# A change to a kernel

A Trainium2 kernel in raw Bass. Each change is traced through the code before it is run; then its result is given, and at the end why.

## The inputs

From the reference program:

~~~python
kernel_name = 'mk_vit_tower_cls_d1_tok_img1024_r4_bb9454'
~~~

The reference program's inputs, by name, type and shape:

~~~text
x: float32 [32, 3, 256, 256]
cls_tok: float32 [1, 1, 256]
L0_tok_scharr: float32 [2, 1, 3, 3]
L0_attn_w_qkv: float32 [256, 768]
L0_attn_b_qkv: float32 [768]
L0_attn_w_out: float32 [256, 256]
L0_attn_b_out: float32 [256]
L0_ffn_clip_x: float32 [1]
L0_ffn_clip_down: float32 [1]
L0_ffn_w_gate: float32 [704, 256]
L0_ffn_w_up: float32 [704, 256]
L0_ffn_w_down: float32 [256, 704]
~~~

## The kernel

This version passes the check below. Parts that the changes do not touch are left out, as marked.

~~~python
import concourse.bass as bass
from concourse import mybir
from contextlib import ExitStack
import numpy as np
B, CH, IMG, D = 32, 3, 256, 256
T = IMG + 1
H, HD = 16, 16
I = 704
P = 128
QT = IMG // P
KC = D // P
KT = 3
KW = P
KFIRST = [0, KW, T - KW]
KEYS = [KW] * KT
Q0 = [0] + [KW * k - 1 for k in range(1, KT)]
QN = [IMG - q for q in Q0]
QAT = [sum(QN[:k]) for k in range(KT)]
QEND = QAT[-1] + QN[-1]
Q_SLOT, K_SLOT = (0, 1, 2, 0, 1, 0), (0, 0, 0, 1, 1, 2)
NS = len(Q_SLOT)
SR = NS * HD
S1, S0 = 0, T
SD = S0 + 1 - (S1 + P + 1)
GB, GR = 8, IMG // 8
GK = GR + 2
GRAY = (0.2989, 0.587, 0.114)
EPS = 1e-5
NEG = -1e30
QMAX = 127.0
MAGIC = 1.5 * 2.0 ** 23
IT = (I + P - 1) // P
IW = [min(P, I - P * k) for k in range(IT)]
TB = 512
NB = B * IMG // TB
C_ID, C_MS, C_SEL = 0, P, 2 * P
C_BAND = C_SEL + 2 * P
C_END = C_BAND + 3 * GR
def gst_row(dx, i):
    return GR * dx + i if i < GR else 3 * GR + 2 * dx + i - GR
# ... lines 41 to 54 left out
def head_at(i):
    return 8 * (i % 2) + i // 2
def vit_tower(nc, x, cls_tok, scharr, w_qkv, b_qkv, w_out, b_out, clip_x, clip_down,
              w_gate, w_up, w_down, table, out):
    fp32, bf16 = mybir.dt.float32, mybir.dt.bfloat16
    ALU, ACT, AX = mybir.AluOpType, mybir.ActivationFunctionType, mybir.AxisListType
    gray_dram = nc.dram_tensor("gray_dram", [IMG + 2, IMG + 2], fp32, kind="Internal").ap()
    ctx = ExitStack()
    with ctx:
        def sb(name, shape, dt=fp32):
            return ctx.enter_context(nc.sbuf_tensor(name, shape, dt))
        def sem(name):
            return ctx.enter_context(nc.semaphore(name))
# ... lines 68 to 74 left out
        one = sb("one", [P, P])
# ... lines 76 to 89 left out
        wdT = qst_[:, 0:IT, :]
# ... lines 91 to 95 left out
        def sb(name, shape, dt=fp32):
            return attention.enter_context(nc.sbuf_tensor(name, shape, dt))
# ... lines 98 to 145 left out
        def pb(name, shape):
            return attention.enter_context(nc.psum_tensor(name, shape, fp32))
        SX = pb("SX", [P, 2, 512])
        ST = pb("ST", [P, 2, 512])
        G = pb("G", [P, 2, 512])
        M = [pb(f"M{i}", [P, 512]) for i in range(2)]
# ... lines 152 to 203 left out
        LN = 7
        XS = 4
        def wait(eng, s, b, per, k):
            if isinstance(b, int):
                if 0 <= b < B:
                    eng.wait_ge(s, b * per + k)
            else:
                eng.wait_ge(s, b * per + k)
        def wait2(eng, s, b, par, per):
            if not isinstance(b, int):
                eng.wait_ge(s[par], (b - par) * (per // 2) + per)
            elif 0 <= b < B:
                eng.wait_ge(s[par], per * (b // 2 + 1))
        def valid(b):
            return not isinstance(b, int) or 0 <= b < B
        LAST = 6
        HEAD, TAIL = 8, B - 2
        def pipeline(eng, step, head=HEAD, tail=TAIL, end=B + LAST):
            for n in range(head):
                step(n, n % 2)
            with eng.Fori(head // 2, tail // 2) as pair:
                for par in range(2):
                    step(pair * 2 + par, par)
            for n in range(tail, end):
                step(n, n % 2)
        def rows2(b):
            return slice(2 * b, 2 * b + 2) if isinstance(b, int) else bass.ds(b * 2, 2)
        def row_of(b, t):
            return slice(2 * b + t, 2 * b + t + 1) if isinstance(b, int) else bass.ds(b * 2 + t, 1)
        w_loaded = sem("w_loaded")
        w_step = sem("w_step")
        w_pe, w_copied = sem("w_pe"), sem("w_copied")
        TW = [(w, k) for w in range(2) for k in range(IT)] + [(2, k) for k in range(KC)]
        def w_ready(w, k):
            return w * (1 + 2 * 2 + 2 * IT) + (1 + 2 * 2 if w < 2 else 1 + 2) + 2 * (k + 1)
        W_READY = w_ready(2, KC - 1) + KC
        FIN = B + LAST - 1
        N_CONST, N_WO, N_INIT = 25, 10, 5 + 2 * (2 + KT - 1)
# ... lines 242 to 244 left out
            def const(dst, src, slow=False):
                sp.dma_start(dst, src, allow_slow_non_contiguous=slow).then_inc(s_const, 16)
# ... lines 247 to 284 left out
            def load_x(b, par):
                src = xv[b] if isinstance(b, int) else xv[bass.ds(b, 1)].rearrange("o p c t w -> (o p) c t w")
                for c in range(CH):
                    sp.dma_start(xin[par][:, c, :, :], src[:, c]).then_inc(x_loaded[par], 16)
            load_x(0, 0)
            def max_rows(b, par, half_):
                if valid(b):
                    wait(sp, msplit, b, 2, half_ + 1)
                    sp.dma_start(qst[par][SR:SR + 2, 8 * half_:8 * half_ + 8, :], mpart[half_][:, :]
                                 ).then_inc(m_loaded[half_], 16)
            def step(n, par):
                bW, bC, bP, bS, bT, bO = n - 1, n - 2, n - 3, n - 4, n - 5, n - 6
                odd = 1 - par
                max_rows(bT, odd, 1)
                if valid(bO):
                    wait(sp, den_moved, bO, 64, 64)
                    for j in range(4):
                        sp.dma_start(yun[32 * j + HD:32 * j + 2 * HD, 0:4:2, :], yun[32 * j:32 * j + HD, 1:4:2, :]
                                     ).then_inc(y_moved, 16)
                    wait(sp, rec_done, bO, 1, 1)
                    wait(sp, rec_spread, bO - 1, 1, 1)
                    sp.dma_start(rec[:, :], den[:, :]).then_inc(rec_moved, 16)
                if valid(bW):
                    wait(sp, gray_step, bW, 2, 2)
                    wait(sp, gst_loaded, bC, 96, 96)
                    for t in range(QT):
                        sp.dma_start(gray_dram[1 + P * t:1 + P * t + P, 1:1 + IMG],
                                     gray[:, t, :]).then_inc(gray_saved, 16)
                if valid(n + 1):
                    wait(sp, gray_step, bW, 2, 2)
                    load_x(n + 1, odd)
                if valid(bW):
                    wait(sp, gray_saved, bW, 32, 32)
                    wait(sp, conv_done, bC, 2, 2)
                    for dx in range(3):
                        for row, k, at in ((0, GR, GR * dx), (GR, 2, 3 * GR + 2 * dx)):
                            src = bass.AP(gray_dram.tensor, dx + row * (IMG + 2),
                                          [[IMG + 2, k], [GR * (IMG + 2), GB], [1, IMG]])
                            sp.dma_start(gst[at:at + k, :, :], src).then_inc(gst_loaded, 16)
                max_rows(bS, par, 0)
                if valid(bS):
                    wait(sp, v_last, bS, 1, 1)
                    wait(sp, pv_done, bT - 1, 4, 4)
                    sp.dma_start(vaug[par][KW - 1:KW, KT - 1, :, 0:HD], vlast[:, :].rearrange("p (h d) -> p h d", d=HD)
                                 ).then_inc(v_placed[par], 16)
                if valid(bP):
                    wait(sp, sT_done, bT, 8, 8)
                    wait(sp, k_low, bP, 1, 1)
                    for s, i in enumerate(K_SLOT):
                        sp.dma_start(kst[odd][s:SR:NS, :, :], kpart[:, i, :, :]).then_inc(kst_loaded[odd], 16)
                if valid(bP):
                    wait(sp, q_low, bP, 1, 1)
                    for s, i in enumerate(Q_SLOT):
                        sp.dma_start(qst[odd][s:SR:NS, :, :], qpart[:, i, :, :]).then_inc(qst_loaded[odd], 16)
                if valid(bT):
                    wait(sp, yun_ready, bT, 2, 2)
                    for j in range(4):
                        sp.dma_start(den[32 * j:32 * j + 32, :], yun[32 * j + HD:32 * j + HD + 1, :, :]
                                     ).then_inc(den_moved, 16)
                if isinstance(n, int) and n == B + 1:
                    for src, dst in ((w_gate, wraw[0]), (w_up, wraw[1])):
                        sp.dma_start(dst[:, 0:IT - 1, :], src[0:P * (IT - 1)].rearrange("(k p) d -> p k d", p=P)
                                     ).then_inc(w_loaded, 16)
                        sp.dma_start(dst[0:IW[-1], IT - 1, :], src[P * (IT - 1):I]).then_inc(w_loaded, 16)
                if isinstance(n, int) and n == B + 2:
                    sp.dma_start(wraw[2][:, :, :], w_down.rearrange("(k p) i -> p k i", p=P)).then_inc(w_loaded, 16)
                    for i, c in enumerate((clip_x, clip_down)):
                        sp.dma_start(clip[:, i:i + 1], c.rearrange("(o n) -> o n", o=1).broadcast_to([P, 1])
                                     ).then_inc(w_loaded, 16)
# ... lines 354 to 357 left out
            def fill(dst, value):
                nc.gpsimd.memset(dst, value).then_inc(s_init, 1)
                count[0] += 1
                pool.wait_ge(s_init, count[0])
# ... lines 362 to 373 left out
            def select(b, g):
                if valid(b):
                    wait(pool, ticked, b - 1, 4, g + 1)
                    wait(pool, exp_done, b, 8, 2 * g + 2)
                    nc.gpsimd.tensor_tensor(tick[:, g, :], half[:, :], half[:, :], ALU.add).then_inc(ticked, 1)
                    p = prob[:, g % 2, :, 0:2 * IMG].rearrange("p j (k q) -> p j k q", k=2)[:, :, :, 0:P - 1]
                    nc.gpsimd.affine_select(p, p, [[0, 4], [-1, 2], [1, P - 1]], ALU.is_ge, 0.0, base=1,
                                            channel_multiplier=-1).then_inc(sel_done, 1)
            def step(n, par):
                bC, bP, bS, bT, bO = n - 2, n - 3, n - 4, n - 5, n - 6
                select(bT, 1)
                if valid(bS):
                    wait(pool, v_first, bS, 2, 1)
                    row = vcls[:, :].rearrange("p (h d) -> p h d", d=HD)
                    unit = one[0:1, 0:HD].rearrange("p (o d) -> p o d", o=1).broadcast_to([1, H, HD])
                    nc.gpsimd.tensor_tensor(vaug[par][0:1, 0, :, 0:HD], row, unit, ALU.mult).then_inc(v_ready, 1)
                if valid(bP):
                    wait(pool, kx_ready, bP, 4, 4)
                    wait(pool, k_low, bP - 1, 1, 1)
                    nc.gpsimd.tensor_tensor(kr[:, :, 1:T], kx[:, :, 1:T], kpart[:, 0, :, 1:T], ALU.subtract
                                            ).then_inc(k_rest, 1)
                select(bT, 2)
                if valid(bP):
                    wait(pool, k_mid, bP, 1, 1)
                    nc.gpsimd.tensor_tensor(kpart[:, 2, :, 1:T], kr[:, :, 1:T], kpart[:, 1, :, 1:T], ALU.subtract
                                            ).then_inc(k_low, 1)
                    wait(pool, qx_ready, bP, 4, 4)
                    wait(pool, q_low, bP - 1, 1, 1)
                    nc.gpsimd.tensor_tensor(qr[:, :, :], qx[:, :, :], qpart[:, 0, :, :], ALU.subtract
                                            ).then_inc(q_rest, 1)
                if valid(bC):
                    wait(pool, ln1, bC, LN, LN)
                    wait(pool, xhat_done, bC - 1, 2, 2)
                    nc.gpsimd.tensor_tensor(rs1[:, :], ve1[:, :], half[:, :], ALU.pow).then_inc(rs1_step, 1)
                    nc.gpsimd.tensor_tensor(nmean[:, :], ag1[:, :, 0], minus[:, :], ALU.mult).then_inc(rs1_step, 1)
                    wait(pool, rs1_step, bC, 2, 2)
                    nc.gpsimd.tensor_tensor(nb1[:, :], nmean[:, :], rs1[:, :], ALU.mult).then_inc(rs1_done, 1)
                select(bT, 3)
                if valid(bP):
                    wait(pool, q_mid, bP, 1, 1)
                    nc.gpsimd.tensor_tensor(qpart[:, 2, :, :], qr[:, :, :], qpart[:, 1, :, :], ALU.subtract
                                            ).then_inc(q_low, 1)
                select(bS, 0)
                if valid(bO):
                    wait(pool, ln2, bO, LN, LN)
                    wait(pool, x2_step, bO - 1, XS, XS)
                    nc.gpsimd.tensor_tensor(rstd2[:, rows2(bO)], ve2[:, :], half[:, :], ALU.pow
                                            ).then_inc(rs2_done, 1)
                if valid(n):
                    wait(pool, gray_scaled, n, 3, 3)
                    wait(pool, gray_saved, n - 1, 32, 32)
                    src = lambda c: xin[par][:, c, :, :]
                    nc.gpsimd.tensor_tensor(gray[:, :, :], src(0), src(1), ALU.add).then_inc(gray_step, 1)
                    wait(pool, gray_step, n, 2, 1)
                    nc.gpsimd.tensor_tensor(gray[:, :, :], gray[:, :, :], src(2), ALU.add).then_inc(gray_step, 1)
# ... lines 429 to 469 left out
                def absolute(t):
                    if valid(bC):
                        wait(act, conv_done, bC, 2, t + 1)
                        wait(act, ln1, bC - 1, LN, 2 * t + 1)
                        nc.scalar.activation(habs[:, t, :, :], M[1][:, :].rearrange("p (f w) -> p f w", f=2),
                                             ACT.Abs, scale=0.5).then_inc(abs_done, 1)
                def unnormalised(k):
                    if valid(bT):
                        wait(act, pv_done, bT, 4, 2 * k + 2)
                        if k == 0:
                            wait(act, yn_done, bT - 1, 1, 1)
                        nc.scalar.copy(yun[:, 2 * k:2 * k + 2, :], G[:, k, :].rearrange("p (g t) -> p g t", g=2)
                                       ).then_inc(yun_ready, 1)
# ... lines 483 to 538 left out
        def _(dve):
# ... lines 540 to 609 left out
            def split(b, half_):
                if valid(b):
                    wait(dve, mT_done, b, 2, half_ + 1)
                    wait(dve, m_loaded[half_], b - 1, 16, 16)
                    nc.vector.tensor_copy(mpart[half_][:, :], M[1][0:H, 0:IMG]).then_inc(msplit, 1)
            bo2 = bo_row[:, :].rearrange("p (o d) -> p o d", o=1).broadcast_to([P, QT, D])
            def edge_tile(b, t):
                if valid(b):
                    wait(dve, abs_done, b, 2, t + 1)
                    if t == 0:
                        wait(dve, xhat_done, b - 1, 2, 2)
                        wait(dve, edge_saved, b - 1, 1, 1)
                    nc.vector.tensor_tensor(edge[:, t, :], habs[:, t, 0, :], habs[:, t, 1, :], ALU.add
                                            ).then_inc(ln1, 1)
                    wait(dve, ln1, b, LN, 2 * t + 1)
                    nc.vector.bn_stats(st1[:, t, :], edge[:, t, :]).then_inc(ln1, 1)
            def edge_stats(b):
                if valid(b):
                    wait(dve, ln1, b, LN, 4)
                    wait(dve, rs1_done, b - 1, 1, 1)
                    nc.vector.tensor_reduce(seen1[:, :], half[:, :], AX.X, ALU.max)
                    for t in range(QT):
                        nc.vector.bn_aggr(ag1[:, t, :], st1[:, t, :]).then_inc(ln1, 1)
                    wait(dve, ln1, b, LN, 6)
                    nc.vector.tensor_scalar(ve1[:, :], ag1[:, :, 1], EPS, None, ALU.add).then_inc(ln1, 1)
            def edge_kept(b):
                if valid(b):
                    wait(dve, ln1, b, LN, 3)
                    nc.vector.tensor_tensor(h2[:, rows2(b), :], edge[:, :, :], bo2, ALU.add).then_inc(edge_saved, 1)
# ... lines 639 to 653 left out
            def go(ins):
                ins.then_inc(w_step, 1)
                w_steps[0] += 1
                dve.wait_ge(w_step, w_steps[0])
# ... lines 658 to 677 left out
            def step(n, par):
# ... lines 679 to 713 left out
                if valid(bP):
# ... lines 715 to 717 left out
                    wait2(dve, v_placed, bP - 1, par, 16)
                    nc.vector.tensor_tensor(vlast[:, :], M[1][0:1, 0:D], bv_row[0:1, :], ALU.add).then_inc(v_last, 1)
                    for k in range(QT):
                        nc.vector.tensor_tensor(va[:, k, :, 0:HD],
# ... lines 722 to 725 left out
                if valid(bO):
# ... lines 727 to 732 left out
                    nc.vector.tensor_reduce(colmax[:, rows2(bO)], x2[:, :, :], AX.X, ALU.max,
                                            apply_absolute_value=True)
                    nc.vector.tensor_reduce(mean2[:, rows2(bO)], ag2[:, :, 0:1], AX.X, ALU.max).then_inc(x2_step, 2)
                if isinstance(n, int) and n == FIN - 1:
                    dve.wait_ge(w_loaded, 16 * 7)
# ... lines 738 to 740 left out
        def _(pe):
# ... lines 742 to 769 left out
            def turn(tiles):
                for i in tiles:
                    w, k = TW[i]
                    pe.wait_ge(w_step, w_ready(w, k))
                    if i >= 2:
                        pe.wait_ge(w_copied, i - 1)
# ... lines 776 to 785 left out
                    last.then_inc(w_pe, 1)
            def step(n, par):
                bC, bP, bS, bT, bO = n - 2, n - 3, n - 4, n - 5, n - 6
                odd = 1 - par
# ... lines 790 to 903 left out
                def spread_rec():
                    if valid(bO):
                        wait(pe, rec_moved, bO, 16, 16)
                        wait(pe, yun_ready, bO, 2, 2)
                        for c in range(KC):
                            last = mm(G[:, 1, IMG * c:IMG * c + IMG], tab[0:H, C_SEL + P * c:C_SEL + P * c + P],
                                      rec[:, :], start=True, stop=True)
                        last.then_inc(rec_spread, 1)
# ... lines 912 to 972 left out
        def sb(name, shape, dt=fp32):
            return ctx.enter_context(nc.sbuf_tensor(name, shape, dt))
        h_dram = nc.dram_tensor("h_dram", [NB, P, IT, TB], fp32, kind="Internal").ap()
        TT = TB // P
        NR = NB - 4
        sd_row = sb("sd_row", [P, D])
# ... lines 979 to 981 left out
        asc = sb("asc", [P, 2])
        ainv = sb("ainv", [P, 2])
        gsc, usc, hsc = sb("gsc", [P, IT]), sb("usc", [P, IT]), sb("hsc", [P, IT])
        nbias = sb("nbias", [P, B * QT])
        NC = B
        hcls = sb("hcls", [NC, D])
        cst2 = sb("cst2", [NC, 8])
        ccls = sb("ccls", [NC, D])
        pmax = sb("pmax", [P, NB + 1, IT])
        xn = [w[:, 0:TT, :] for w in wraw[0:2]]
        xqT = [sb(f"xqT{i}", [P, KC, TB], bf16) for i in range(2)]
        silu = sb("silu", [P, 2, TB])
        hb = [sb(f"hb{i}", [P, IT, TB]) for i in range(2)]
        hkept = [sb(f"hkept{i}", [P, IT, TB]) for i in range(NB - NR)]
        hq = [sb(f"hq{i}", [P, IT, TB], bf16) for i in range(2)]
        xqTc = sb("xqTc", [P, KC, NC], bf16)
        hbc, hqc = sb("hbc", [P, IT, NC]), sb("hqc", [P, IT, NC], bf16)
        oy = xn
        XP = ctx.enter_context(nc.psum_tensor("XP", [P, 2, 512], fp32))
        GU = [ctx.enter_context(nc.psum_tensor(f"GU{i}", [P, 2, 512], fp32)) for i in range(3)]
        c_step, c_pe, c_pool, c_act = sem("c_step"), sem("c_pe"), sem("c_pool"), sem("c_act")
# ... lines 1003 to 1007 left out
        gu_done, silu_done = sem("gu_done"), sem("silu_done")
        prod_done = sem("prod_done")
        pmax_done = sem("pmax_done")
        h_saved = [sem(f"h_saved{i}") for i in range(2)]
        h_loaded = [sem(f"h_loaded{i}") for i in range(2)]
        hscaled = sem("hscaled")
        hq_ready = sem("hq_ready")
        down_done = sem("down_done")
        oscaled = sem("oscaled")
        oy_ready = sem("oy_ready")
        o_saved = [sem(f"o_saved{i}") for i in range(2)]
        oc_saved = sem("oc_saved")
        def waitb(eng, s, b, per, k):
            if not isinstance(b, int) or 0 <= b < NB:
                eng.wait_ge(s, b * per + k)
        def on(b):
            return not isinstance(b, int) or 0 <= b < NB
        def pipe(eng, step):
            for n in range(NB + 2):
                step(n, n % 2)
        def pipe2(eng, step):
            pipeline(eng, step, NB - NR + 2, NB - 2, NB + 2)
        def at2(m):
            return (m + NR) % NB if isinstance(m, int) else m - (NB - NR)
        def h_of(b, par):
            return hkept[b - NR] if isinstance(b, int) and b >= NR else hb[par]
        def parts(b):
            d = h_dram[b] if isinstance(b, int) else h_dram[bass.ds(b, 1)].rearrange("o p k t -> (o p) k t")
            return (d[:, 0:IT - 1, :], slice(0, P), slice(0, IT - 1)), \
                (d[0:IW[-1], IT - 1:IT, :], slice(0, IW[-1]), slice(IT - 1, IT))
        def tile_of(b, t, w):
            return slice((b * TT + t) * w, (b * TT + t + 1) * w) if isinstance(b, int) else \
                bass.ds((b * TT + t) * w, w)
# ... lines 1041 to 1043 left out
        def _(sp):
            def save(n, par):
                b = n - 2
                if on(b) and h_of(b, par) is hb[par]:
                    waitb(sp, prod_done, b, IT, IT)
                    for d, ps, ks in parts(b):
                        sp.dma_start(d, hb[par][ps, ks, :]).then_inc(h_saved[par], 16)
            pipe(sp, save)
            for i in range(2):
                sp.wait_ge(h_saved[i], 32 * (NR // 2))
            sp.wait_ge(pmax_done, NR)
            def fetch(m, par):
                if on(m) and not (isinstance(m, int) and m < NB - NR):
                    if not (isinstance(m, int) and m < NB - NR + 2):
                        waitb(sp, hq_ready, m - 2, 1, 1)
                    for d, ps, ks in parts(at2(m)):
                        sp.dma_start(hb[par][ps, ks, :], d).then_inc(h_loaded[par], 16)
            for m in range(NB - NR, NB - NR + 2):
                fetch(m, m % 2)
            def load(n, par):
                if not (isinstance(n, int) and n < NB - NR + 2):
                    fetch(n, par)
                m = n - 2
                if on(m):
                    b = at2(m)
                    waitb(sp, oy_ready, m, 1, 1)
                    for i in range(2):
                        img = b * 2 + i
                        dst = out[img] if isinstance(b, int) else \
                            out[bass.ds(img, 1)].rearrange("o t d -> (o t) d")
                        sp.dma_start(dst[1:T].rearrange("(t p) d -> p t d", p=P),
                                     oy[par][:, QT * i:QT * i + QT, :]).then_inc(o_saved[par], 16)
            pipe2(sp, load)
            sp.wait_ge(c_step, 21)
            sp.dma_start(out[:, 0, :], hcls[:, :]).then_inc(oc_saved, 16)
            for i in range(2):
                sp.wait_ge(o_saved[i], 32 * (NB // 2))
            sp.wait_ge(oc_saved, 16)
        @block.gpsimd
        def _(pool):
            pool.wait_ge(c_step, 5)
            nc.gpsimd.tensor_tensor(cst2[:, 7:8], cst2[:, 7:8], half[0:NC, 0:1], ALU.pow).then_inc(c_pool, 1)
            pool.wait_ge(c_step, 9)
            nc.gpsimd.partition_all_reduce(gmx[:, 0:1], amx[:, 0:1], P, bass.bass_isa.ReduceOp.max).then_inc(c_pool, 1)
            pool.wait_ge(c_step, 14)
            def quantise(n, par):
                if on(n):
                    waitb(pool, xnorm, n, TT, TT)
                    nc.gpsimd.tensor_scalar(xn[par][:, :, :], xn[par][:, :, :], ainv[:, 0:1], MAGIC,
                                            ALU.mult, ALU.add).then_inc(xquant, 1)
                    waitb(pool, xquant, n, 2, 1)
                    nc.gpsimd.tensor_scalar(xn[par][:, :, :], xn[par][:, :, :], MAGIC + QMAX, MAGIC - QMAX - 1,
                                            ALU.min, ALU.max).then_inc(xquant, 1)
            pipe(pool, quantise)
            pool.wait_ge(c_step, 17)
            nc.gpsimd.partition_all_reduce(gmx[:, 1:2], amx[:, 1:2], P, bass.bass_isa.ReduceOp.max).then_inc(c_pool, 1)
            def add(n, par):
                if on(n - 2):
                    b = at2(n - 2)
                    waitb(pool, oscaled, n - 2, 2, 2)
                    o = oy[par][:, :, :].rearrange("p t d -> p (t d)")
                    rows = slice(b * TT * D, (b + 1) * TT * D) if isinstance(b, int) else \
                        bass.ds(b * (TT * D), TT * D)
                    nc.gpsimd.tensor_tensor(o, o, h2f[:, rows], ALU.add).then_inc(oy_ready, 1)
            pipe2(pool, add)
        @block.scalar
        def _(act):
            nc.scalar.activation(sg[:, :], clip[:, :], ACT.Exp, scale=-1.0).then_inc(sig_act, 1)
            act.wait_ge(c_pe, 3)
            nc.scalar.activation(xqTc[:, :, :], XP[:, 0, 0:KC * NC].rearrange("p (c t) -> p c t", c=KC),
                                 ACT.Copy, bias=-MAGIC).then_inc(c_act, 1)
            act.wait_ge(c_pe, 4)
            for k in range(IT):
                last = nc.scalar.activation(silu[0:IW[k], 0, NC * k:NC * k + NC], GU[0][0:IW[k], 0, NC * k:NC * k + NC],
                                            ACT.Silu, scale=gsc[0:IW[k], k:k + 1])
            last.then_inc(c_act, 1)
            def first(n, par):
                bT, bG = n - 1, n - 2
                if on(n):
                    waitb(act, xq_t, n - 2, 1, 1)
                    if isinstance(n, int) and n == 0:
                        act.wait_ge(c_step, 7)
                    for t in range(TT):
                        i = tile_of(n, t, 1)
                        nc.scalar.activation(xn[par][:, t, :], h2f[:, tile_of(n, t, D)], ACT.Identity,
                                             bias=nbias[:, i], scale=rstd2[:, i]).then_inc(xnorm, 1)
                if on(bG):
                    for k in range(IT):
                        waitb(act, gu_done, bG, IT, k + 1)
                        if k >= 2:
                            waitb(act, prod_done, bG, IT, k - 1)
                        else:
                            waitb(act, prod_done, bG - 1, IT, IT - 1 + k)
                        nc.scalar.activation(silu[0:IW[k], k % 2, :], GU[k % 3][0:IW[k], 0, :], ACT.Silu,
                                             scale=gsc[0:IW[k], k:k + 1]).then_inc(silu_done, 1)
                if on(bT):
                    waitb(act, xq_t, bT, 1, 1)
                    waitb(act, gu_done, bT - 2, IT, IT)
                    nc.scalar.activation(xqT[1 - par][:, :, :], XP[:, :, :], ACT.Copy, bias=-MAGIC
                                         ).then_inc(xqT_ready, 1)
            pipe(act, first)
            act.wait_ge(c_step, 20)
            for k in range(IT):
                last = nc.scalar.activation(hqc[0:IW[k], k, :], hbc[0:IW[k], k, :], ACT.Copy, bias=-MAGIC)
            last.then_inc(c_act, 1)
            def second(n, par):
                m = n - 1
                if on(m):
                    h = h_of(at2(m), 1 - par)
                    waitb(act, hscaled, m, IT + 1, IT + 1)
                    waitb(act, down_done, m - 2, 2, 2)
                    nc.scalar.activation(hq[1 - par][:, 0:IT - 1, :], h[:, 0:IT - 1, :], ACT.Copy, bias=-MAGIC)
                    nc.scalar.activation(hq[1 - par][0:IW[-1], IT - 1, :], h[0:IW[-1], IT - 1, :],
                                         ACT.Copy, bias=-MAGIC).then_inc(hq_ready, 1)
            pipe2(act, second)
        @block.vector
        def _(dve):
            steps = {w_step: W_READY, c_step: 0}
            def go(s, ins):
                ins.then_inc(s, 1)
                steps[s] += 1
                dve.wait_ge(s, steps[s])
# ... lines 1166 to 1169 left out
            go(c_step, nc.vector.memset(pmax[:, :, IT - 1:IT], 0.0))
            dve.wait_ge(c_pe, 1)
            go(c_step, nc.vector.tensor_copy(hcls[:, :], GU[2][0:NC, 0, 0:D]))
            go(c_step, nc.vector.bn_stats(cst2[:, 0:6], hcls[:, :]))
            go(c_step, nc.vector.bn_aggr(cst2[:, 6:8], cst2[:, 0:6]))
            go(c_step, nc.vector.tensor_scalar(cst2[:, 7:8], cst2[:, 7:8], EPS, None, ALU.add))
            dve.wait_ge(c_pe, 2)
            nc.vector.tensor_copy(sd_row[:, :], GU[2][:, 1, 0:D]).then_inc(sd_copied, 1)
            dve.wait_ge(c_pool, 1)
            go(c_step, nc.vector.tensor_scalar(ccls[:, :], hcls[:, :], cst2[:, 6:7], cst2[:, 7:8],
# ... lines 1180 to 1195 left out
            go(c_step, nc.vector.tensor_scalar(ccls[:, :], ccls[:, :], MAGIC + QMAX, MAGIC - QMAX - 1,
                                               ALU.min, ALU.max))
            dve.wait_ge(c_act, 2)
            for k in range(IT):
                last = nc.vector.tensor_tensor(hbc[0:IW[k], k, :], silu[0:IW[k], 0, NC * k:NC * k + NC],
# ... lines 1201 to 1206 left out
            def first(n, par):
                b = n - 2
                if on(b):
                    h = h_of(b, par)
                    for k in range(IT):
                        waitb(dve, silu_done, b, IT, k + 1)
                        if k == 0:
                            if not isinstance(b, int):
                                dve.wait_ge(h_saved[par], (b - par) * 16)
                            elif 2 <= b < NR:
                                dve.wait_ge(h_saved[par], 32 * (b // 2))
                        nc.vector.tensor_tensor(h[0:IW[k], k, :], silu[0:IW[k], k % 2, :],
                                                GU[k % 3][0:IW[k], 1, :], ALU.mult).then_inc(prod_done, 1)
                        if k == 2:
                            waitb(dve, prod_done, b, IT, 3)
                            nc.vector.tensor_reduce(pmax[:, b:b + 1, 0:3], h[:, 0:3, :], AX.X, ALU.max,
                                                    apply_absolute_value=True)
                    waitb(dve, prod_done, b, IT, IT)
                    nc.vector.tensor_reduce(pmax[0:IW[-1], b:b + 1, IT - 1:IT], h[0:IW[-1], IT - 1:IT, :], AX.X,
                                            ALU.max, apply_absolute_value=True)
                    nc.vector.tensor_reduce(pmax[:, b:b + 1, 3:IT - 1], h[:, 3:IT - 1, :], AX.X,
                                            ALU.max, apply_absolute_value=True).then_inc(pmax_done, 1)
            pipe(dve, first)
            dve.wait_ge(pmax_done, NB)
            go(w_step, nc.vector.tensor_reduce(hsc[:, :], pmax[:, :, :].rearrange("p b k -> p k b"), AX.X, ALU.max))
            nc.vector.tensor_tensor(hsc[:, 0:IT - 1], hsc[:, 0:IT - 1], usc[:, 0:IT - 1], ALU.mult)
# ... lines 1233 to 1237 left out
            go(w_step, nc.vector.reciprocal(ainv[:, 1:2], asc[:, 1:2]))
            nc.vector.tensor_scalar(hsc[0:IW[-1], IT - 1:IT], usc[0:IW[-1], IT - 1:IT], ainv[0:IW[-1], 1:2],
                                    None, ALU.mult)
            go(w_step, nc.vector.tensor_scalar(hsc[:, 0:IT - 1], usc[:, 0:IT - 1], ainv[:, 1:2], None, ALU.mult))
            go(c_step, nc.vector.tensor_scalar(sd_row[:, :], sd_row[:, :], asc[:, 1:2], None, ALU.mult))
            for k in range(IT):
                last = nc.vector.tensor_scalar(hbc[0:IW[k], k, :], hbc[0:IW[k], k, :], hsc[0:IW[k], k:k + 1],
                                               MAGIC, ALU.mult, ALU.add)
            go(c_step, last)
            for k in range(IT):
                last = nc.vector.tensor_scalar(hbc[0:IW[k], k, :], hbc[0:IW[k], k, :], MAGIC + QMAX,
                                               MAGIC - QMAX - 1, ALU.min, ALU.max)
            go(c_step, last)
            dve.wait_ge(c_pe, 5)
            go(w_step, nc.vector.tensor_tensor(ccls[:, :], XP[0:NC, 0, 0:D], sd_row[0:NC, :], ALU.mult))
            go(c_step, nc.vector.tensor_tensor(hcls[:, :], hcls[:, :], ccls[:, :], ALU.add))
            def second(n, par):
                m = n - 1
                if on(m):
                    h = h_of(at2(m), 1 - par)
                    if not isinstance(m, int):
                        dve.wait_ge(h_loaded[1 - par], (m - (1 - par)) * 16 - (NB - NR) * 16 + 32)
                    elif m >= NB - NR:
                        dve.wait_ge(h_loaded[1 - par], 32 * ((m - (NB - NR)) // 2 + 1))
                    for k in range(IT):
                        v = h[0:IW[k], k, :]
                        nc.vector.tensor_scalar(v, v, hsc[0:IW[k], k:k + 1], MAGIC, ALU.mult, ALU.add
                                                ).then_inc(hscaled, 1)
                    waitb(dve, hscaled, m, IT + 1, IT)
                    for v in (h[0:IW[-1], IT - 1, :], h[:, 0:IT - 1, :]):
                        last = nc.vector.tensor_scalar(v, v, MAGIC + QMAX, MAGIC - QMAX - 1, ALU.min, ALU.max)
                    last.then_inc(hscaled, 1)
                m = n - 2
                if on(m):
                    if not isinstance(m, int):
                        dve.wait_ge(o_saved[par], (m - par) * 16)
                    elif m >= 2:
                        dve.wait_ge(o_saved[par], 32 * (m // 2))
                    for i in range(2):
                        waitb(dve, down_done, m, 2, i + 1)
                        nc.vector.tensor_tensor(oy[par][:, 2 * i:2 * i + 2, :],
                                                GU[i][:, par, :].rearrange("p (t d) -> p t d", t=2),
                                                sd_row2[:, :, :], ALU.mult).then_inc(oscaled, 1)
            sd_row2 = sd_row[:, :].rearrange("p (o d) -> p o d", o=1).broadcast_to([P, 2, D])
            pipe2(dve, second)
        @block.tensor
        def _(pe):
            mm = nc.tensor.matmul
            mm(GU[2][0:NC, 0, 0:D], one[0:1, 0:NC], crow[0:1, 3, :], start=True, stop=True).then_inc(c_pe, 1)
            for k in range(KC):
                last = mm(GU[2][:, 1, P * k:P * k + P], one[:, :], sdiag[:, k, :], start=True, stop=True)
            last.then_inc(c_pe, 1)
            pe.wait_ge(c_step, 14)
            for c in range(KC):
                last = nc.tensor.transpose(XP[:, 0, NC * c:NC * c + NC], ccls[:, P * c:P * c + P], ident[0:NC, 0:NC])
            last.then_inc(c_pe, 1)
            pe.wait_ge(c_act, 1)
            def gate_up(k, g, u, x):
                for o, w in ((g, wgT), (u, wuT)):
                    for c in range(KC):
                        last = mm(o, w[:, c, P * k:P * k + IW[k]], x[:, c, :], start=c == 0, stop=c == KC - 1)
                return last
            for k in range(IT):
                last = gate_up(k, GU[0][0:IW[k], 0, NC * k:NC * k + NC], GU[1][0:IW[k], 0, NC * k:NC * k + NC], xqTc)
            last.then_inc(c_pe, 1)
            pe.wait_ge(c_step, 15)
            def first(n, par):
                bT, bG = n - 1, n - 2
                if on(bG):
                    waitb(pe, xqT_ready, bG, 1, 1)
                    for k in range(IT):
                        if k >= 3:
                            waitb(pe, prod_done, bG, IT, k - 2)
                        else:
                            waitb(pe, prod_done, bG - 1, IT, IT - 2 + k)
                        gate_up(k, GU[k % 3][0:IW[k], 0, :], GU[k % 3][0:IW[k], 1, :], xqT[par]).then_inc(gu_done, 1)
                if on(bT):
                    waitb(pe, xquant, bT, 2, 2)
                    waitb(pe, xqT_ready, bT - 1, 1, 1)
                    for c in range(KC):
                        for t in range(TT):
                            last = nc.tensor.transpose(XP[:, c, P * t:P * t + P],
                                                       xn[1 - par][:, t, P * c:P * c + P], ident)
                    last.then_inc(xq_t, 1)
            pe.wait_ge(sd_copied, 1)
            pipe(pe, first)
            pe.wait_ge(c_act, 3)
            for k in range(IT):
                last = mm(XP[0:NC, 0, 0:D], hqc[0:IW[k], k, :], wdT[0:IW[k], k, :], start=k == 0, stop=k == IT - 1)
            last.then_inc(c_pe, 1)
            def second(n, par):
                b = n - 2
                if on(b):
                    waitb(pe, hq_ready, b, 1, 1)
                    for i in range(2):
                        waitb(pe, oscaled, b - 2, 2, i + 1)
                        for t in range(2):
                            for k in range(IT):
                                tok = P * (2 * i + t)
                                last = mm(GU[i][:, par, D * t:D * t + D], hq[par][0:IW[k], k, tok:tok + P],
                                          wdT[0:IW[k], k, :], start=k == 0, stop=k == IT - 1)
                        last.then_inc(down_done, 1)
            pipe2(pe, second)
def kernel(x, cls_tok, L0_tok_scharr, L0_attn_w_qkv, L0_attn_b_qkv, L0_attn_w_out, L0_attn_b_out,
           L0_ffn_clip_x, L0_ffn_clip_down, L0_ffn_w_gate, L0_ffn_w_up, L0_ffn_w_down):
    import concourse.bacc as bacc
    from concourse.bass_utils import run_bass_kernel_spmd
    given = dict(x=x, cls_tok=cls_tok, scharr=L0_tok_scharr, w_qkv=L0_attn_w_qkv, b_qkv=L0_attn_b_qkv,
                 w_out=L0_attn_w_out, b_out=L0_attn_b_out, clip_x=L0_ffn_clip_x, clip_down=L0_ffn_clip_down,
                 w_gate=L0_ffn_w_gate, w_up=L0_ffn_w_up, w_down=L0_ffn_w_down, table=shape_constants())
    nc = bacc.Bacc("TRN2", target_bir_lowering=False, num_devices=1)
    arrays = {f"in_{name}": np.ascontiguousarray(a) for name, a in given.items()}
    args = [nc.dram_tensor(name, a.shape, mybir.dt.from_np(a.dtype), kind="ExternalInput").ap()
            for name, a in arrays.items()]
    result = nc.dram_tensor("result", (B, T, D), mybir.dt.float32, kind="ExternalOutput").ap()
    vit_tower(nc, *args, result)
    return run_bass_kernel_spmd(nc, [arrays], core_ids=[0]).results[0]["result"]
~~~

## The check

Each version is built for the chip and then run in the instruction-level simulator with its race detector on. The run must end, and the outputs must be finite and agree with the reference within bounds. A version can fail by a data race, a semaphore race, a deadlock, NaN or inf, wrong values, a read of memory that it has not written, or a refusal by the build. The simulator fills memory that was never written with NaN and refuses most reads of bytes that still belong to an earlier tile.

## Change 1, to the kernel above

~~~diff
--- before.py
+++ after.py
@@ -984,13 +984,15 @@
         gsc, usc, hsc = sb("gsc", [P, IT]), sb("usc", [P, IT]), sb("hsc", [P, IT])
         nbias = sb("nbias", [P, B * QT])
         NC = B
+        magic = sb("magic", [P, 1])
         hcls = sb("hcls", [NC, D])
         cst2 = sb("cst2", [NC, 8])
         ccls = sb("ccls", [NC, D])
         pmax = sb("pmax", [P, NB + 1, IT])
         xn = [w[:, 0:TT, :] for w in wraw[0:2]]
-        xqT = [sb(f"xqT{i}", [P, KC, TB], bf16) for i in range(2)]
-        silu = sb("silu", [P, 2, TB])
+        work = sb("work", [P, IT, TB])
+        xqT = [work[:, i, :].bitcast(bf16).rearrange("p (c t) -> p c t", c=KC) for i in range(2)]
+        silu = work[:, 2:4, :]
         hb = [sb(f"hb{i}", [P, IT, TB]) for i in range(2)]
         hkept = [sb(f"hkept{i}", [P, IT, TB]) for i in range(NB - NR)]
         hq = [sb(f"hq{i}", [P, IT, TB], bf16) for i in range(2)]
@@ -1009,8 +1011,12 @@
         prod_done = sem("prod_done")
         pmax_done = sem("pmax_done")
         h_saved = [sem(f"h_saved{i}") for i in range(2)]
-        h_loaded = [sem(f"h_loaded{i}") for i in range(2)]
+        h_loaded = [sem(f"h_loaded{i}") for i in range(3)]
         hscaled = sem("hscaled")
+        hscaled_act = sem("hscaled_act")
+        hsc_ready = sem("hsc_ready")
+        A2 = 2
+        s_pad = sem("s_pad")
         hq_ready = sem("hq_ready")
         down_done = sem("down_done")
         oscaled = sem("oscaled")
@@ -1026,11 +1032,24 @@
             for n in range(NB + 2):
                 step(n, n % 2)
         def pipe2(eng, step):
-            pipeline(eng, step, NB - NR + 2, NB - 2, NB + 2)
+            for n in range(NB + 2):
+                step(n, n % 2)
+        FETCHED = list(range(NR - 2))
+        ORDER = [NR - 1, NR - 2]
+        for i in range(NB - NR):
+            ORDER += [NR + i] + FETCHED[2 * i:2 * i + 2]
+        ORDER += FETCHED[2 * (NB - NR):]
+        RING = [work, hb[(NR - 1) % 2], hb[(NR - 2) % 2]]
+        USED = [-1, 0, 1]
+        for i in range(len(FETCHED) - 3):
+            USED.append(ORDER.index(FETCHED[i]))
         def at2(m):
-            return (m + NR) % NB if isinstance(m, int) else m - (NB - NR)
+            return ORDER[m]
         def h_of(b, par):
-            return hkept[b - NR] if isinstance(b, int) and b >= NR else hb[par]
+            return hkept[b - NR] if b >= NR else hb[par]
+        def h_at(m):
+            b = ORDER[m]
+            return RING[b % 3] if b < NR - 2 else h_of(b, b % 2)
         def parts(b):
             d = h_dram[b] if isinstance(b, int) else h_dram[bass.ds(b, 1)].rearrange("o p k t -> (o p) k t")
             return (d[:, 0:IT - 1, :], slice(0, P), slice(0, IT - 1)), \
@@ -1044,34 +1063,31 @@
         def _(sp):
             def save(n, par):
                 b = n - 2
-                if on(b) and h_of(b, par) is hb[par]:
+                if on(b) and b < NR - 2:
                     waitb(sp, prod_done, b, IT, IT)
                     for d, ps, ks in parts(b):
                         sp.dma_start(d, hb[par][ps, ks, :]).then_inc(h_saved[par], 16)
             pipe(sp, save)
             for i in range(2):
-                sp.wait_ge(h_saved[i], 32 * (NR // 2))
-            sp.wait_ge(pmax_done, NR)
-            def fetch(m, par):
-                if on(m) and not (isinstance(m, int) and m < NB - NR):
-                    if not (isinstance(m, int) and m < NB - NR + 2):
-                        waitb(sp, hq_ready, m - 2, 1, 1)
-                    for d, ps, ks in parts(at2(m)):
-                        sp.dma_start(hb[par][ps, ks, :], d).then_inc(h_loaded[par], 16)
-            for m in range(NB - NR, NB - NR + 2):
-                fetch(m, m % 2)
+                sp.wait_ge(h_saved[i], 32 * len(FETCHED[i::2]))
+            sp.wait_ge(gu_done, NB * IT)
+            sp.wait_ge(prod_done, NB * IT)
+            def fetch(i):
+                if USED[i] >= 0:
+                    sp.wait_ge(hq_ready, USED[i] + 1)
+                for d, ps, ks in parts(FETCHED[i]):
+                    sp.dma_start(RING[i % 3][ps, ks, :], d).then_inc(h_loaded[i % 3], 16)
+            fetch(0)
             def load(n, par):
-                if not (isinstance(n, int) and n < NB - NR + 2):
-                    fetch(n, par)
+                for i in range(len(FETCHED)):
+                    if USED[i] == n - 1 and n >= 1:
+                        fetch(i)
                 m = n - 2
                 if on(m):
                     b = at2(m)
                     waitb(sp, oy_ready, m, 1, 1)
                     for i in range(2):
-                        img = b * 2 + i
-                        dst = out[img] if isinstance(b, int) else \
-                            out[bass.ds(img, 1)].rearrange("o t d -> (o t) d")
-                        sp.dma_start(dst[1:T].rearrange("(t p) d -> p t d", p=P),
+                        sp.dma_start(out[2 * b + i][1:T].rearrange("(t p) d -> p t d", p=P),
                                      oy[par][:, QT * i:QT * i + QT, :]).then_inc(o_saved[par], 16)
             pipe2(sp, load)
             sp.wait_ge(c_step, 21)
@@ -1081,6 +1097,11 @@
             sp.wait_ge(oc_saved, 16)
         @block.gpsimd
         def _(pool):
+            nc.gpsimd.memset(magic[:, :], MAGIC).then_inc(s_pad, 1)
+            for i, w in enumerate([work] + hb + hkept):
+                pool.wait_ge(s_pad, i + 1)
+                nc.gpsimd.memset(w[IW[-1]:P, IT - 1, :], 0.0).then_inc(s_pad, 1)
+            pool.wait_ge(s_pad, 1 + 3 + NB - NR)
             pool.wait_ge(c_step, 5)
             nc.gpsimd.tensor_tensor(cst2[:, 7:8], cst2[:, 7:8], half[0:NC, 0:1], ALU.pow).then_inc(c_pool, 1)
             pool.wait_ge(c_step, 9)
@@ -1102,8 +1123,7 @@
                     b = at2(n - 2)
                     waitb(pool, oscaled, n - 2, 2, 2)
                     o = oy[par][:, :, :].rearrange("p t d -> p (t d)")
-                    rows = slice(b * TT * D, (b + 1) * TT * D) if isinstance(b, int) else \
-                        bass.ds(b * (TT * D), TT * D)
+                    rows = slice(b * TT * D, (b + 1) * TT * D)
                     nc.gpsimd.tensor_tensor(o, o, h2f[:, rows], ALU.add).then_inc(oy_ready, 1)
             pipe2(pool, add)
         @block.scalar
@@ -1142,19 +1162,27 @@
                     nc.scalar.activation(xqT[1 - par][:, :, :], XP[:, :, :], ACT.Copy, bias=-MAGIC
                                          ).then_inc(xqT_ready, 1)
             pipe(act, first)
-            act.wait_ge(c_step, 20)
-            for k in range(IT):
-                last = nc.scalar.activation(hqc[0:IW[k], k, :], hbc[0:IW[k], k, :], ACT.Copy, bias=-MAGIC)
-            last.then_inc(c_act, 1)
+            act.wait_ge(s_pad, 1 + 3 + NB - NR)
+            act.wait_ge(hsc_ready, 1)
             def second(n, par):
+                if on(n):
+                    if ORDER[n] < NR - 2:
+                        act.wait_ge(h_loaded[ORDER[n] % 3], 32 * (ORDER[n] // 3 + 1))
+                    for k in range(A2):
+                        v = h_at(n)[:, k, :]
+                        nc.scalar.activation(v, v, ACT.Identity, bias=magic[:, :], scale=hsc[:, k:k + 1]
+                                             ).then_inc(hscaled_act, 1)
                 m = n - 1
                 if on(m):
-                    h = h_of(at2(m), 1 - par)
-                    waitb(act, hscaled, m, IT + 1, IT + 1)
+                    waitb(act, hscaled, m, IT - A2 + 1, IT - A2 + 1)
                     waitb(act, down_done, m - 2, 2, 2)
-                    nc.scalar.activation(hq[1 - par][:, 0:IT - 1, :], h[:, 0:IT - 1, :], ACT.Copy, bias=-MAGIC)
-                    nc.scalar.activation(hq[1 - par][0:IW[-1], IT - 1, :], h[0:IW[-1], IT - 1, :],
-                                         ACT.Copy, bias=-MAGIC).then_inc(hq_ready, 1)
+                    nc.scalar.activation(hq[1 - par][:, :, :], h_at(m)[:, :, :], ACT.Copy, bias=-MAGIC
+                                         ).then_inc(hq_ready, 1)
+                if n == 3:
+                    act.wait_ge(c_step, 20)
+                    for k in range(IT):
+                        last = nc.scalar.activation(hqc[0:IW[k], k, :], hbc[0:IW[k], k, :], ACT.Copy, bias=-MAGIC)
+                    last.then_inc(c_act, 1)
             pipe2(act, second)
         @block.vector
         def _(dve):
@@ -1222,9 +1250,9 @@
                             nc.vector.tensor_reduce(pmax[:, b:b + 1, 0:3], h[:, 0:3, :], AX.X, ALU.max,
                                                     apply_absolute_value=True)
                     waitb(dve, prod_done, b, IT, IT)
-                    nc.vector.tensor_reduce(pmax[0:IW[-1], b:b + 1, IT - 1:IT], h[0:IW[-1], IT - 1:IT, :], AX.X,
-                                            ALU.max, apply_absolute_value=True)
-                    nc.vector.tensor_reduce(pmax[:, b:b + 1, 3:IT - 1], h[:, 3:IT - 1, :], AX.X,
+                    if b == 0:
+                        dve.wait_ge(s_pad, 1 + 3 + NB - NR)
+                    nc.vector.tensor_reduce(pmax[:, b:b + 1, 3:IT], h[:, 3:IT, :], AX.X,
                                             ALU.max, apply_absolute_value=True).then_inc(pmax_done, 1)
             pipe(dve, first)
             dve.wait_ge(pmax_done, NB)
@@ -1238,46 +1266,47 @@
             go(w_step, nc.vector.reciprocal(ainv[:, 1:2], asc[:, 1:2]))
             nc.vector.tensor_scalar(hsc[0:IW[-1], IT - 1:IT], usc[0:IW[-1], IT - 1:IT], ainv[0:IW[-1], 1:2],
                                     None, ALU.mult)
-            go(w_step, nc.vector.tensor_scalar(hsc[:, 0:IT - 1], usc[:, 0:IT - 1], ainv[:, 1:2], None, ALU.mult))
-            go(c_step, nc.vector.tensor_scalar(sd_row[:, :], sd_row[:, :], asc[:, 1:2], None, ALU.mult))
-            for k in range(IT):
-                last = nc.vector.tensor_scalar(hbc[0:IW[k], k, :], hbc[0:IW[k], k, :], hsc[0:IW[k], k:k + 1],
-                                               MAGIC, ALU.mult, ALU.add)
-            go(c_step, last)
-            for k in range(IT):
-                last = nc.vector.tensor_scalar(hbc[0:IW[k], k, :], hbc[0:IW[k], k, :], MAGIC + QMAX,
-                                               MAGIC - QMAX - 1, ALU.min, ALU.max)
-            go(c_step, last)
-            dve.wait_ge(c_pe, 5)
-            go(w_step, nc.vector.tensor_tensor(ccls[:, :], XP[0:NC, 0, 0:D], sd_row[0:NC, :], ALU.mult))
-            go(c_step, nc.vector.tensor_tensor(hcls[:, :], hcls[:, :], ccls[:, :], ALU.add))
+            nc.vector.tensor_scalar(hsc[:, 0:IT - 1], usc[:, 0:IT - 1], ainv[:, 1:2], None, ALU.mult
+                                    ).then_inc(hsc_ready, 1)
+            dve.wait_ge(hsc_ready, 1)
             def second(n, par):
                 m = n - 1
                 if on(m):
-                    h = h_of(at2(m), 1 - par)
-                    if not isinstance(m, int):
-                        dve.wait_ge(h_loaded[1 - par], (m - (1 - par)) * 16 - (NB - NR) * 16 + 32)
-                    elif m >= NB - NR:
-                        dve.wait_ge(h_loaded[1 - par], 32 * ((m - (NB - NR)) // 2 + 1))
-                    for k in range(IT):
+                    h = h_at(m)
+                    if ORDER[m] < NR - 2:
+                        dve.wait_ge(h_loaded[ORDER[m] % 3], 32 * (ORDER[m] // 3 + 1))
+                    for k in range(A2, IT):
                         v = h[0:IW[k], k, :]
                         nc.vector.tensor_scalar(v, v, hsc[0:IW[k], k:k + 1], MAGIC, ALU.mult, ALU.add
                                                 ).then_inc(hscaled, 1)
-                    waitb(dve, hscaled, m, IT + 1, IT)
-                    for v in (h[0:IW[-1], IT - 1, :], h[:, 0:IT - 1, :]):
-                        last = nc.vector.tensor_scalar(v, v, MAGIC + QMAX, MAGIC - QMAX - 1, ALU.min, ALU.max)
-                    last.then_inc(hscaled, 1)
+                    dve.wait_ge(hscaled_act, A2 * (m + 1))
+                    waitb(dve, hscaled, m, IT - A2 + 1, IT - A2)
+                    nc.vector.tensor_scalar(h[:, :, :], h[:, :, :], MAGIC + QMAX, MAGIC - QMAX - 1, ALU.min, ALU.max
+                                            ).then_inc(hscaled, 1)
+                if n == 1:
+                    go(c_step, nc.vector.tensor_scalar(sd_row[:, :], sd_row[:, :], asc[:, 1:2], None, ALU.mult))
                 m = n - 2
                 if on(m):
-                    if not isinstance(m, int):
-                        dve.wait_ge(o_saved[par], (m - par) * 16)
-                    elif m >= 2:
+                    if m >= 2:
                         dve.wait_ge(o_saved[par], 32 * (m // 2))
                     for i in range(2):
                         waitb(dve, down_done, m, 2, i + 1)
                         nc.vector.tensor_tensor(oy[par][:, 2 * i:2 * i + 2, :],
                                                 GU[i][:, par, :].rearrange("p (t d) -> p t d", t=2),
                                                 sd_row2[:, :, :], ALU.mult).then_inc(oscaled, 1)
+                if n == 2:
+                    for k in range(IT):
+                        last = nc.vector.tensor_scalar(hbc[0:IW[k], k, :], hbc[0:IW[k], k, :], hsc[0:IW[k], k:k + 1],
+                                                       MAGIC, ALU.mult, ALU.add)
+                    go(c_step, last)
+                    for k in range(IT):
+                        last = nc.vector.tensor_scalar(hbc[0:IW[k], k, :], hbc[0:IW[k], k, :], MAGIC + QMAX,
+                                                       MAGIC - QMAX - 1, ALU.min, ALU.max)
+                    go(c_step, last)
+                if n == 6:
+                    dve.wait_ge(c_pe, 5)
+                    go(w_step, nc.vector.tensor_tensor(ccls[:, :], XP[0:NC, 0, 0:D], sd_row[0:NC, :], ALU.mult))
+                    go(c_step, nc.vector.tensor_tensor(hcls[:, :], hcls[:, :], ccls[:, :], ALU.add))
             sd_row2 = sd_row[:, :].rearrange("p (o d) -> p o d", o=1).broadcast_to([P, 2, D])
             pipe2(dve, second)
         @block.tensor
@@ -1321,10 +1350,6 @@
                     last.then_inc(xq_t, 1)
             pe.wait_ge(sd_copied, 1)
             pipe(pe, first)
-            pe.wait_ge(c_act, 3)
-            for k in range(IT):
-                last = mm(XP[0:NC, 0, 0:D], hqc[0:IW[k], k, :], wdT[0:IW[k], k, :], start=k == 0, stop=k == IT - 1)
-            last.then_inc(c_pe, 1)
             def second(n, par):
                 b = n - 2
                 if on(b):
@@ -1337,6 +1362,12 @@
                                 last = mm(GU[i][:, par, D * t:D * t + D], hq[par][0:IW[k], k, tok:tok + P],
                                           wdT[0:IW[k], k, :], start=k == 0, stop=k == IT - 1)
                         last.then_inc(down_done, 1)
+                if n == 4:
+                    pe.wait_ge(c_act, 3)
+                    for k in range(IT):
+                        last = mm(XP[0:NC, 0, 0:D], hqc[0:IW[k], k, :], wdT[0:IW[k], k, :],
+                                  start=k == 0, stop=k == IT - 1)
+                    last.then_inc(c_pe, 1)
             pipe2(pe, second)
 def kernel(x, cls_tok, L0_tok_scharr, L0_attn_w_qkv, L0_attn_b_qkv, L0_attn_w_out, L0_attn_b_out,
            L0_ffn_clip_x, L0_ffn_clip_down, L0_ffn_w_gate, L0_ffn_w_up, L0_ffn_w_down):
~~~

### Trace

**Step 1. The diff in order.**
- Allocations: new `magic` [P,1]. `work` [P,6,512] fp32 now holds the `xqT` views (slots 0, 1, as bf16) and `silu` (slots 2, 3).
- Semaphores: third `h_loaded`, new `hscaled_act`, `hsc_ready`, `s_pad`, and `A2 = 2`.
- `pipe2` fully unrolled; `FETCHED`, `ORDER`, `RING`, `USED`, `h_at` define the second pass.
- SP: saves only b < 10, fetches through a three-buffer ring, loses its `pmax_done` wait.
- Pool: memsets `magic` and the upper half of slot 5 in seven buffers.
- ACT: scales k = 0, 1 in place; one full conversion to `hq`; CLS conversion moved to n = 3.
- DVE: one merged maximum over 3:6; scales k = 2..5; one full clamp; `sd_row` at n = 1, CLS scaling at n = 2, CLS output at n = 6.
- PE: CLS down matmul moved from before `pipe2` to n = 4.

**Step 2. Constants.** NB = 16, IT = 6, IW[-1] = 64, NR = 12, four `hkept`. `FETCHED` is 0..9. `ORDER` is [11,10,12,0,1,13,2,3,14,4,5,15,6,7,8,9], all 16 blocks once. `USED` is [-1,0,1,3,4,6,7,9,10,12], ten entries. Ring slot 0 is `work`, slot 1 `hb[1]` (holds block 11, position 0), slot 2 `hb[0]` (block 10, position 1). `USED` 0 and 1 therefore name the right last users, and `USED[9]` = 12 is the position of block 6, which shares slot 0.

**Step 3. Aliasing in `work`.** An `xqT` view takes 512 fp32 = 1024 bf16 = KC·TB elements, so the size is exact. `silu` is two 512-wide slots; the CLS use reaches column 192. Could fetch(0) overwrite live data? SP waits `gu_done` ≥ 96, so PE has read the last `xqT`, and `prod_done` ≥ 96, so DVE has read the last `silu`. ACT's writes precede both through `xqT_ready` and `silu_done`. The CLS read of `silu` is earlier on DVE; some lines following it are left out, but the `prod_done` increments come later on that FIFO engine.

**Step 4. Padding.** `s_pad` counts 1 for `magic` plus 7 memsets: 8 = 1 + 3 + 4. The waits inside run 1..7, then 8. DVE waits for 8 at b == 0 before reading `h[:, 3:IT, :]`; ACT waits for 8 before `second`. Are padding bytes ever unwritten when the full clamp or `hq` conversion reads them? Products and DMAs touch only [0:64] in slot 5, so the padding stays at zero, then at MAGIC-128 after a clamp. PE reads `hq[par][0:IW[k], k, ...]`, never the padding. Zeros do not alter an absolute maximum. Pool starts with these memsets and no wait, so nothing circular arises.

**Step 5. Saves.** SP saves blocks 0..9, five per parity, 160 per semaphore. DVE at b = 10 and 11 waits 32·5 = 160, reachable. SP's closing wait is 32·5 as well, so every `h_dram` read follows its write.

**Step 6. Lost `pmax_done` wait on SP.** Could fetch(1) overwrite `hb[1]` while the maximum reads it? Fetch(1) waits `hq_ready` ≥ 1; ACT reaches that after `hsc_ready`, which DVE gives after `dve.wait_ge(pmax_done, NB)`. Ordered.

**Step 7. Fetch schedule.** Fetches 1..9 are issued at SP n = 1,2,4,5,7,8,10,11,13. The blocks are needed by ACT at n = 4,6,7,9,10,12,13,14,15. Fetch 9 waits `hq_ready` 13, which ACT gives in second(13); that call scales block 7, fetched at n = 10. ACT needs block 9 at n = 15. Does an output wait ahead of a fetch close a cycle? SP's load(12) waits `oy_ready` 11, from Pool n = 12 behind DVE n = 12, which needs ACT n = 11 and PE n = 12, with `hq_ready` 11 from ACT n = 11. None needs fetch 9.
`h_loaded`: block 0 needs 32, block 3 64, block 9 128 on semaphore 0. Two DMAs give 32 each time. Fetch i+3 follows consumption of fetch i, so increments of two fetches never overlap, which the Trainium skill's page "DMA: Bandwidth & Descriptors" warns against.

**Step 8. Split scaling.** Position m: ACT adds 2 to `hscaled_act` in second(m). DVE adds 4 to `hscaled` in second(m+1), waits 2(m+1) and 5m+4, then clamps and reaches 5m+5, exactly ACT's wait. m = 0: 2, 4, 5. m = 7: 16, 39, 40. m = 15: 32, 79, 80. ACT's slots 0, 1 and DVE's 2..5 are disjoint before the clamp. While DVE works on position m, ACT may scale m+1: the pairs hb[1]/hb[0], work/hb[1], work/hb[1] for blocks 6/7, and hb[0]/work for 8/9 are different buffers.
ACT's first in-place scaling of `hb[1]` reads products from DVE; `hsc_ready` covers them, and also the `hsc` columns. The Trainium skill's page "ScalarE: Activation LUTs" has scale and bias applied as one fused multiply-add, so adding MAGIC rounds once in fp32; against DVE at most a near-tie changes by one quantum. `magic` is fp32 [P,1] in SBUF, legal as a per-partition bias.

**Step 9. Moved CLS work.** `c_step`: 17 before; 18 at n = 1 (`sd_row`), 19 and 20 at n = 2, 21 at n = 6. `sd_row2` is first read at n = 2, after `go` waited for 18. ACT at n = 3 waits 20. DVE's n = 2 requires `hscaled_act` 4 and `down_done` 2, from ACT n = 1 and PE n = 2, so 20 arrives. PE waits `c_act` 3 at n = 4 after ACT's n = 3. DVE waits `c_pe` 5 at n = 6. No loop. The dropped `w_step` increment is tracked by `steps`; no printed second-phase wait on another engine uses it.

**Step 10. Removed PE wait.** `c_act` 3 also separated GU's old readers from PE's `second`. Is PE's first write to `GU[0][:, 0]` now racing ACT or DVE? It waits `hq_ready` ≥ 1; ACT gives this after its own GU reads and after `hscaled`, which follows DVE's product reads. Closed. `XP` bank 0 is written at n = 4 behind `c_act` 3, after ACT's last `XP` read, and read by DVE after `c_pe` 5. Neither `second` nor the output path uses XP otherwise.

**Step 11. Buffers of `hq` and `oy`.** `hq[1-par]` is rewritten only after `down_done` for m-2. `oy` still waits 32·(m//2) on `o_saved`. The output row `out[2*b+i]` follows `ORDER`, and Pool's `h2f` rows use the same b.

**Step 12. Space.** `work` replaces 8192 bytes with 12288; growth is 4096 bytes plus `magic`. The persistent allocations are left out in part, so no total can be formed. The Trainium skill gives about 208 KiB usable.

**Step 13. Weighing.** No order, count or uninitialised read was found open. The riskiest new access is fetch(0) into `work`, closed by `sp.wait_ge(gu_done, NB * IT)` and `sp.wait_ge(prod_done, NB * IT)`. Residual risk lies in the unseen space total and rounding. The forecast is a pass.

Verdict before the run: it passes the check (chance of passing: 87 in 100).

### Result

The version passed the check. It also gave the right result on a Trainium2 chip.

## Why change 1 passed

A near version failed with a data race:

~~~text
RaceCondition: Serialization hazard (Pool instruction with Q7 core 4 writing SBUF partitions 64-79 then Pool instruction with Q7 core 0 writing SBUF partitions 64-79): the earlier instruction is Pool instruction #628 and engine Pool is only synchronized with Pool instructions through #627 when the current instruction issues; two Q7 cores both reading, or both writing, the same 16 SBUF partitions at the same time can corrupt data and hang the Pool engine (seen on trn2 hardware). Make the Pool engine wait for the earlier instruction's completion before it issues the current one.
Earlier instruction:
[cut]
~~~

From that version to this one:

~~~diff
--- before.py
+++ after.py
@@ -1099,6 +1099,8 @@
         def _(pool):
             nc.gpsimd.memset(magic[:, :], MAGIC).then_inc(s_pad, 1)
-            for w in [work] + hb + hkept:
+            for i, w in enumerate([work] + hb + hkept):
+                pool.wait_ge(s_pad, i + 1)
                 nc.gpsimd.memset(w[IW[-1]:P, IT - 1, :], 0.0).then_inc(s_pad, 1)
+            pool.wait_ge(s_pad, 1 + 3 + NB - NR)
             pool.wait_ge(c_step, 5)
             nc.gpsimd.tensor_tensor(cst2[:, 7:8], cst2[:, 7:8], half[0:NC, 0:1], ALU.pow).then_inc(c_pool, 1)
~~~

The easiest place to break is Pool's opening. `nc.gpsimd.memset(magic[:, :], MAGIC)` starts at partition 0, so Q7 core 4 writes partitions 64-79. The first pad memset, `w[IW[-1]:P, IT - 1, :]`, starts at partition 64, so core 0 writes those same partitions. The buffers differ; the clash is between cores. The rule comes from the message: two Q7 cores both writing the same 16 partitions at once can corrupt data and hang Pool. The counting of cores from the operand's start partition is a settled fact.

The near version has no Pool wait between the two memsets. Its message names core 4 then core 0 on 64-79, with instruction #628 not waited for. #628 is likely the `magic` memset. In the passing version `pool.wait_ge(s_pad, i + 1)` at i = 0 waits for 1, which is that memset's completion.

The later pad memsets all start at 64, so they share one core map. The closing `pool.wait_ge(s_pad, 1 + 3 + NB - NR)` waits for 8 and finishes them before later Pool work, including the start-0 `partition_all_reduce` over P. Whether that closing wait alone is needed was not run.

The trace in hindsight. The forecast was right, but the core hazard was never tested. Step 4 recounted the waits (1..7, then 8) and used them only for padding and circularity. One phrase there is false: "Pool starts with these memsets and no wait". Only the `magic` memset has no wait before it; seven `pool.wait_ge(s_pad, i + 1)` stand between the memsets, and the first prevents the near version's fault. Step 13 named fetch(0) as the riskiest access and passed over this one.

The recounted `ORDER`, `USED`, save total 160, `hscaled` 5, 40 and 80, and `c_step` 18 to 21 hold. The result settles step 12's open space total and step 8's rounding within the check's bounds. Step 3 leans partly on left-out lines after the CLS read.

To carry over. When adding Pool instructions, compare operand start partitions as well as buffers: where a start-0 instruction is followed by a start-64 one over the same partitions, look for a Pool wait on the first one's completion between them.
